# A change to a kernel

A Trainium2 kernel in raw Bass. Each change is traced through the code before it is run; then its result is given, and at the end why.

## The inputs

From the reference program:

~~~python
kernel_name = 'mk_macaron_d1_jaxref_r8_a7ddfe'
_drawn_inputs = setup_inputs
def setup_inputs(seed: int=0):
    np.random.seed(seed)
    _w = jnp.asarray
    def _L0_attn_setup():
        import jax, jax.numpy as jnp
        import numpy as np
        H = 32
        DN = 128
        DR = 64
        DV = 128
        DQ = DN + DR
        HID = 512
        NEG_INF = -1e+30
        key = jax.random.key(seed)
        k0, k1, k2, k3 = jax.random.split(key, 4)
        B, S = (4, 128)
        hidden_states = jax.random.normal(k0, (B, S, HID), dtype=jnp.float32)
        wq = jax.random.normal(k1, (HID, H * DQ), dtype=jnp.float32) * 0.02
        wkv = jax.random.normal(k2, (HID, H * (DN + DV) + DR), dtype=jnp.float32) * 0.02
        wo = jax.random.normal(k3, (H * DV, HID), dtype=jnp.float32) * 0.02
        return {'hidden_states': hidden_states, 'wq': wq, 'wkv': wkv, 'wo': wo}
    _L0_attn_in = _L0_attn_setup()
    def _L0_ffn_setup():
        import jax, jax.numpy as jnp
        import numpy as np
        BATCH, SEQ, D = (2, 256, 512)
        K, TOPK, RANK = (64, 16, 16)
        ALPHA = 32.0
        SCALING = ALPHA / RANK
        key = jax.random.key(seed)
        k1, k2, k3, k4 = jax.random.split(key, 4)
        x = jax.random.normal(k1, (BATCH, SEQ, D), dtype=jnp.float32)
        A = jax.random.normal(k2, (K, RANK, D), dtype=jnp.float32) * 0.02
        B = jax.random.normal(k3, (K, D, RANK), dtype=jnp.float32) * 0.02
        Wr = jax.random.normal(k4, (K, D), dtype=jnp.float32) * 0.02
        return {'x': x, 'A': A, 'B': B, 'Wr': Wr}
    _L0_ffn_in = _L0_ffn_setup()
    _d = {'L0_attn_hidden_states': _L0_attn_in['hidden_states'], 'L0_attn_wq': _L0_attn_in['wq'], 'L0_attn_wkv': _L0_attn_in['wkv'], 'L0_attn_wo': _L0_attn_in['wo'], 'L0_ffn_A': _L0_ffn_in['A'], 'L0_ffn_B': _L0_ffn_in['B'], 'L0_ffn_Wr': _L0_ffn_in['Wr']}
    _x0 = _d['L0_attn_hidden_states']
    _d['L0_attn_hidden_states'] = jax.random.normal(jax.random.fold_in(jax.random.key(seed), 1), (4, 256, 512), dtype=_x0.dtype)
    del _x0
    return _d
def setup_inputs(seed=0):
    import zlib
    import numpy as np
    out = dict(_drawn_inputs(seed))
    spreads = {}
    factors = {'L0_attn_wq': 4.189, 'L0_ffn_A': 2.73, 'L0_ffn_Wr': 2.896}
    for name, (base, spread) in spreads.items():
        noise = np.random.default_rng([zlib.crc32(name.encode()), seed]).standard_normal(out[name].shape)
        drawn = base * np.exp(spread * noise) if base else spread * noise
        out[name] = jnp.asarray(drawn.astype(out[name].dtype))
    for name, factor in factors.items():
        out[name] = (out[name] * factor).astype(out[name].dtype)
    return out
~~~

## The kernel

This version passes the check below. Parts that the changes do not touch are left out, as marked.

~~~python
from contextlib import ExitStack
import concourse.bass as bass
from concourse import mybir
F32 = mybir.dt.float32
F32R = mybir.dt.float32r
ALU = mybir.AluOpType
ACT = mybir.ActivationFunctionType
P = 128
D = 512
KD = D // P
TOKENS = 1024
NT = TOKENS // P
SEQ = 256
HALF = TOKENS // 2
TH = NT // 2
HEADS = 32
DH = 128
PAIRS = HEADS // 2
EXPERTS = 64
RANK = 16
TOPK = 16
KR = EXPERTS * RANK
NR = KR // P
UPW = EXPERTS + KR
WARM = 10
DC = 4
CHUNKS = ((0, 384), (384, 768), (768, UPW))
FIRST = ((0, 384), (384, UPW))
HEAD = (0, 1, 1, 0)
B11, B21, B12, B22, T1, T2, T3, N4 = range(8)
S3, A11, A12, A22, S1, S2, S4 = range(7)
A21 = S3
# ... lines 33 to 35 left out
V_WEIGHT = (A11, A12, S2, S3, A22, S1, S4)
V_TOKEN = (B11, B21, T2, T3, N4, T1, B22)
V_ACC = (0, 2, 5, 6)
# ... lines 39 to 45 stand in the diff
KEPT = (B22, B11, B21, T3, T1, T2, N4)
OG = PAIRS // 2
OGROUPS = 7 * OG
# ... lines 49 to 54 stand in the diff
TAKEN = -3.0e38
BIG = 3.0e38
def build_macaron(nc, x_in, up_w, down_w, wqk, wv, wo, out):
    ctx = ExitStack()
    with ctx:
        base = 2048
        where = {}
        def place(name, shape, dtype, at=None):
            nonlocal base
            size = 4
            for n in shape[1:]:
                size *= n
            off = base if at is None else at
            if at is None:
                base += -(-size // 32) * 32
            where[name] = off
            return nc.alloc_sbuf_tensor_at(name, shape, dtype, offset=off)
        x = place("x", [P, NT, D], F32)
# ... lines 73 to 78 left out
        ring0 = place("ring0", [P, 2, 2, D], F32R)
        stage = {g: place(f"stage_w{g}", [P, 7, 2 * DH], F32) for g in "qk"}
        upT_hi = place("upT_hi", [P, KD, UPW], F32R)
        upT_lo = place("upT_lo", [P, KD, UPW], F32R)
        downT_hi = place("downT_hi", [P, NR, D], F32R)
        downT_lo = place("downT_lo", [P, NR, D], F32R)
        v = place("v", [P, 2, 2, 2, 2 * DH], F32R)
        v_raw = place("v_raw", [P, 2, 2, 2 * DH], F32)
        s1 = place("s1", [P, HALF], F32)
        s2 = place("s2", [P, HALF], F32)
        s7 = {g: place(f"s7{g}", [P, HALF], F32) for g in "qk"}
        xa = place("xa", [P, D], F32)
# ... lines 91 to 110 left out
        at = where["upT_hi"]
# ... lines 112 to 117 left out
        at = where["downT_hi"]
# ... lines 119 to 126 left out
        hT_hi = place("hT_hi", [P, NR, P], F32R, at=where["v"])
        hT_lo = place("hT_lo", [P, NR, P], F32R, at=where["v"] + 4 * NR * P)
        hg = place("hg", [P, KR], F32, at=where["v_raw"])
        xT_hi = place("xT_hi", [P, KD, P], F32R, at=where["s7q"])
        xT_lo = place("xT_lo", [P, KD, P], F32R, at=where["s7k"])
        xn = place("xn", [P, D], F32, at=where["s2"])
        xT1_hi = place("xT1_hi", [P, KD, P], F32R, at=where["s1"])
        xT1_lo = place("xT1_lo", [P, KD, P], F32R, at=where["xa"])
        stage_v = [place("stage_v0", [P, 7, 2, D], F32, at=where["wq_hi"]),
                   place("stage_v1", [P, 7, 2, D], F32, at=where["upT_hi"] + 16 * D)]
        ring = [ring0, place("ring1", [P, 2, 2, D], F32R, at=where["upT_hi"])]
        at = where["upT_hi"] + 16 * D + 56 * D
        ring.append(place("ring2", [P, 2, 2, D], F32R, at=at))
        vs2 = place("vs2", [P, TH, D], F32, at=at + 16 * D)
        vs17 = place("vs17", [P, TH, D], F32, at=where["s1"])
        out_hl = [place("out_hl0", [P, 2, 2, 2, 2 * DH], F32R, at=at + 32 * D),
                  place("out_hl1", [P, 2, 2, 2, 2 * DH], F32R, at=where["v"])]
        out_raw = [place("out_raw0", [P, 2, 2, 2 * DH], F32, at=at + 48 * D),
                   place("out_raw1", [P, 2, 2, 2 * DH], F32, at=where["v_raw"])]
        keep_v = nc.dram_tensor("keep_v", [PAIRS, 2, 2, P, 2 * 2 * DH], F32, kind="Internal").ap()
        keep_vraw = nc.dram_tensor("keep_vraw", [PAIRS, 2, 2, P, 2 * DH], F32, kind="Internal").ap()
        half1_raw = place("half1_raw", [P, 2, 2, HALF], F32, at=where["xc_lo"] + 4 * 2 * HALF * B12)
        comb_raw = place("comb_raw", [P, 4, 2, HALF], F32, at=where["xc_lo"] + 4 * 2 * HALF * T1)
# ... lines 150 to 158 stand in the diff
        for i, a in enumerate((early, at, at + slot, at + 3 * slot)):
            o_hi.append(place(f"o_hi{i}", [P, 2, HALF], F32R, at=a))
            o_lo.append(place(f"o_lo{i}", [P, 2, HALF], F32R, at=a + slot // 2))
            o_raw.append(place(f"o_raw{i}", [P, 2, HALF], F32, at=a + slot // 2))
        for i, a in enumerate((at + 4 * slot, at + 5 * slot, at + 2 * slot)):
            ow_hi.append(place(f"ow_hi{i}", [P, 4, 2 * P], F32R, at=a))
            ow_lo.append(place(f"ow_lo{i}", [P, 4, 2 * P], F32R, at=a + slot // 2))
            ow_raw.append(place(f"ow_raw{i}", [P, 4, 2 * P], F32, at=a + slot // 2))
        csum = [place("csum0", [P, HALF], F32, at=at + 6 * slot), place("csum1", [P, HALF], F32, at=where["xa"])]
        os17 = place("os17", [P, 2, HALF], F32, at=where["v"])
        os2 = place("os2", [P, 2, HALF], F32, at=where["v"] + 8 * HALF)
        keep_o = {b: nc.dram_tensor(f"keep_o{b}", [PAIRS, P, HALF], F32, kind="Internal").ap() for b in KEPT}
# ... lines 171 to 174 left out
        downT2_hi = place("downT2_hi", [P, NR, D], F32R, at=where["xc_hi"])
        downT2_lo = place("downT2_lo", [P, NR, D], F32R, at=where["xc_hi"] + 4 * NR * D)
        keep_up = [nc.dram_tensor(f"keep_up{i}", [P, KD * UPW], F32, kind="Internal").ap() for i in range(2)]
        keep_down = [nc.dram_tensor(f"keep_down{i}", [P, NR * D], F32, kind="Internal").ap() for i in range(2)]
# ... lines 179 to 185 left out
        names = """x0_loaded x1_loaded xr_loaded up0_loaded up1_loaded up2_loaded up3_loaded
# ... lines 187 to 194 left out
            kept upagain_loaded downagain_loaded comb_step comb_hi comb_split
# ... lines 196 to 199 left out
            qx_ready kx_ready qy_ready ky_ready q_snap k_snap q_sum k_sum
            scores_ready smax_ready exp_done rinv_ready p_ready pT_ready pT_hi_done pT_split
            q_hi_done q_split q22_split k_hi_done k_split k22_split
# ... lines 203 to 209 stand in the diff
        down_loaded = [s[f"down{c}_loaded"] for c in range(DC)]
        def down_chunk(tensor, c):
            return tensor[:, c * NR // DC:(c + 1) * NR // DC, :].rearrange("p k n -> p (k n)")
        def wait_alone(eng, sem, value):
            if not isinstance(value, int):
                value = eng.to_reg(value)
                eng.wait_ge(s["half_ready"], 1)
            eng.wait_ge(sem, value)
        def mm3(dst, a_hi, a_lo, b_hi, b_lo, first, last, onto=False):
            nc.tensor.matmul(dst, a_hi, b_lo, start=first, stop=False, skip_group_check=onto)
            nc.tensor.matmul(dst, a_lo, b_hi, start=False, stop=False, skip_group_check=onto)
            return nc.tensor.matmul(dst, a_hi, b_hi, start=False, stop=last, skip_group_check=onto)
# ... lines 222 to 226 left out
        def pe_ffn_up_first(pe):
            pe.wait_ge(s["xT_split"], 1)
            for k in range(KD):
                if k == KD - 1:
                    pe_ffn_transpose(pe, 1)
                for c, (a, b) in enumerate(CHUNKS):
# ... lines 233 to 236 left out
                    last = mm3(ub[c][:, 0:b - a], xT_hi[:, k, :], xT_lo[:, k, :],
                               upT_hi[:, k, a:b], upT_lo[:, k, a:b], k == 0, k == KD - 1)
                    if k == KD - 1:
                        last.then_inc(s["up_ready"], 1)
        def pe_ffn_up(pe, n, entry=False):
            pe.wait_ge(s["xT_split"], n + 1)
            for c, (a, b) in enumerate(CHUNKS):
# ... lines 244 to 268 left out
        def pe_ffn_down(pe, n, dst=fb, first=False, last_tile=False, again=False):
# ... lines 270 to 292 left out
        def pe_m1(pe, g, p):
# ... lines 294 to 296 left out
            product(g, acc[g], A11, B11, False).then_inc(s[f"{g}x_ready"], 1)
        def pe_m2(pe, g, p):
# ... lines 299 to 302 left out
            product(g, yz, A12, B21, False).then_inc(s[f"{g}y_ready"], 1)
        def pe_m6(pe, g, p):
            pe.wait_ge(s[f"{g}_snap"], 3 * p + 1)
            product(g, acc[g], S2, T2, True).then_inc(s[f"{g}x_ready"], 1)
        def pe_m7(pe, g, p, free=None):
# ... lines 308 to 311 left out
            product(g, yz, S3, T3, False).then_inc(s[f"{g}y_ready"], 1)
        def pe_m4(pe, g, p):
            pe.wait_ge(s[f"{g}_snap"], 3 * p + 3)
            product(g, yz, A22, N4, True).then_inc(s[f"{g}y_ready"], 1)
        def pe_m5(pe, g, p):
            pe.wait_ge(s[f"{g}_snap"], 3 * p + 2)
            product(g, acc[g], S1, T1, True).then_inc(s[f"{g}x_ready"], 1)
        def pe_m3(pe, g, p):
            pe.wait_ge(s[f"w{g}_split"], 2 * p + 2)
            pe.wait_ge(s[f"{g}_sum"], 3 * p + 3)
            product(g, acc[g], S4, B22, True).then_inc(s[f"{g}x_ready"], 1)
# ... lines 323 to 334 left out
        def pe_v(pe, g, i, c):
# ... lines 336 to 363 left out
            cols = slice(c * P, (c + 1) * P)
# ... lines 365 to 372 left out
        def pe_o(pe, m, c):
            i, g = divmod(m, OG)
            if c == 0:
                if m % 2 == 0:
                    pe.wait_ge(s["wo_split"], m // 2 + 1)
                pe.wait_ge(s["o_split"], m + 1)
                if g == 0:
                    if i == 0:
                        pe.wait_ge(s["k_split"], 3 * PAIRS)
                    elif i == 1:
                        pe.wait_ge(s["pT_split"], 8 * PAIRS)
# ... lines 384 to 396 left out
            for a in range(2):
                cols = slice(a * P, (a + 1) * P)
# ... lines 399 to 402 left out
        def pe_back(pe, r):
            if r == 0:
                pe.wait_ge(s["av_copied"], 4 * PAIRS)
            else:
                pe.wait_ge(s["ct_added"], r)
            if r % 2 == 0:
                if r < 6:
                    pe.wait_ge(s["o_sum"], r + 2)
                else:
                    pe.wait_ge(s["o_c12"], 2)
            for k in range(2):
                t = 2 * (r % 2) + k
                for a in range(2):
                    last = nc.tensor.transpose(ct[:, (2 * k + a) * P:(2 * k + a + 1) * P],
                                               csum[a][:, t * P:(t + 1) * P], ident[:])
            last.then_inc(s["ct_ready"], 1)
        def pe_scores(pe, p, j):
# ... lines 420 to 425 left out
            for b in range(2):
                nc.tensor.matmul(sp[b][:, 0:P], raw["q"][:, j, b * P:(b + 1) * P],
                                 raw["k"][:, j, b * P:(b + 1) * P], start=True, stop=True)
                mm3(sp[b][:, P:3 * P], hi["q"][:, j, b * P:(b + 1) * P],
                    lo_t["q"][:, j, b * P:(b + 1) * P], hi["k"][:, j, b * SEQ:(b + 1) * SEQ],
                    lo_t["k"][:, j, b * SEQ:(b + 1) * SEQ], True, True).then_inc(s["scores_ready"], 1)
# ... lines 432 to 439 left out
        def pe_attend(pe, p, j):
# ... lines 441 to 448 left out
            cols = slice(head * DH, (head + 1) * DH)
# ... lines 450 to 517 left out
        def act_att_transposed_half1(act, t, src=lb):
            cols = slice((t - TH) * P, (t - TH + 1) * P)
# ... lines 520 to 522 left out
            act_copy(xc_hi[:, B12:B22 + 1, :, cols].rearrange("p i k t -> p (i k) t"),
                     src[:, :].rearrange("p (k t) -> p k t", k=KD)).then_inc(s["xaT_hi_done"], 1)
        def act_combined(act, t):
            cols = slice((t - TH) * P, (t - TH + 1) * P)
            act.wait_ge(s["comb_step"], 6 * (t - TH + 1))
            act_copy(xc_hi[:, T1:N4 + 1, :, cols].rearrange("p i k t -> p (i k) t"),
                     comb_raw[:, :, :, cols].rearrange("p i k t -> p (i k) t")).then_inc(s["comb_hi"], 1)
# ... lines 530 to 544 left out
        def act_rounded(g, i, src):
            act_copy(raw[g][:, i, :].rearrange("p (b t) -> p b t", b=2), first_blocks(src))
            act_copy(unit_tile(hi, g, i), to_split(src, g)).then_inc(s[f"{g}_hi_done"], 1)
        def act_snap1(act, g, p):
# ... lines 549 to 553 left out
            act_copy(s1[:, :], acc[g][:, :]).then_inc(s[f"{g}_snap"], 1)
        def act_snap2(act, g, p):
# ... lines 556 to 560 left out
            act_copy(s2[:, :], acc[g][:, :]).then_inc(s[f"{g}_snap"], 1)
# ... lines 562 to 584 left out
        def wait_stored(eng, g, block, c):
            uses = 2 * g + block // 2
            if uses > 0:
                eng.wait_ge(s[f"stored{block % 2}_{c}"], 32 * uses)
        def act_v_weight(act, n):
# ... lines 590 to 597 left out
            if V_WEIGHT[i] in (S1, S2, S3, S4):
                act.wait_ge(s["v_weight_sum"], 4 * g + {S1: 1, S2: 2, S3: 3, S4: 4}[V_WEIGHT[i]])
            act_copy(ring[n % SLOTS][:, 0, :, :], stage_v[min(g, 1)][:, V_WEIGHT[i], :, :]).then_inc(s["v_weight_hi"], 1)
        def act_v_snap(act, g, i, c):
            name, dst = {0: ("v_snap1", vs17), 2: ("v_snap2", vs2), 3: ("v_snap7", vs17)}[i]
# ... lines 603 to 609 left out
            act_copy(dst[:, c, :], v_bank(i, c)[:, :]).then_inc(s[name], 1)
# ... lines 611 to 716 left out
                    act_c21(act, "k", p + 1)
                else:
                    act_c12(act, "k", p + 1)
# ... lines 720 to 749 stand in the diff
            act_copy(o_hi[n][:, :, :].rearrange("p c n -> p (c n)"),
                     o_raw[n][:, :, :].rearrange("p c n -> p (c n)")).then_inc(s["o_hi_s"], 1)
        def act_o_snap(act, name, dst, i):
            act.wait_ge(s["o_used"], OG * (i + 1))
            for a in range(2):
                act_copy(dst[:, a, :], (oacc if i in O_ACC else oyz)[a][:, :]).then_inc(s[name], 1)
        def act_output(act):
            for m in range(7, OGROUPS):
# ... lines 758 to 768 left out
            act.wait_ge(s["o_used"], OGROUPS)
            for a in range(2):
                act_copy(csum[a][:, :], oacc[a][:, :]).then_inc(s["o_c12"], 1)
        def lo(dst, src, hi):
            return nc.vector.tensor_tensor(dst, src, hi.bitcast(F32), ALU.subtract)
        def dve_stats(dve, n, which, src):
            stats, var = (s["stats_a"], s["var_a"]) if which == 0 else (s["stats_b"], s["var_b"])
            nc.vector.bn_stats(st[which][:, :], src).then_inc(stats, 1)
            wait_alone(dve, stats, n + 1)
            nc.vector.bn_aggr(mv[which][:, :], st[which][:, :]).then_inc(var, 1)
        def dve_normalise(dve, n, which, src):
            dst, root, done = ((xn, s["rstd_a"], s["xn_ready"]) if which == 0
                               else (xa, s["rstd_b"], s["xa_ready"]))
            dve.wait_ge(root, n + 1)
            nc.vector.tensor_scalar(dst[:, :], src, mv[which][:, 0:1], rstd[which][:, :],
                                    ALU.subtract, ALU.mult).then_inc(done, 1)
        def dve_ffn_transposed(dve, n, xT_hi=xT_hi, xT_lo=xT_lo):
            dve.wait_ge(s["xT_hi_done"], n + 1)
            lo(xT_lo[:, :, :].rearrange("p k t -> p (k t)"), tb[:, :],
# ... lines 788 to 793 left out
        def dve_att_transposed_half1(dve, t):
            h = t - TH
            cols = slice(h * P, (h + 1) * P)
# ... lines 797 to 802 left out
            nc.vector.tensor_tensor(t1, b12, f32(xc_hi, B11), ALU.subtract).then_inc(s["comb_step"], 1)
            nc.vector.tensor_tensor(t3, b22, b12, ALU.subtract).then_inc(s["comb_step"], 1)
            dve.wait_ge(s["comb_step"], n + 1)
            nc.vector.tensor_tensor(t1, t1, f32(xc_lo, B11), ALU.subtract).then_inc(s["comb_step"], 1)
            dve.wait_ge(s["comb_step"], n + 3)
            nc.vector.tensor_tensor(t2, b22, t1, ALU.subtract).then_inc(s["comb_step"], 1)
            dve.wait_ge(s["comb_step"], n + 4)
            nc.vector.tensor_tensor(n4, f32(xc_hi, B21), t2, ALU.subtract).then_inc(s["comb_step"], 1)
            lo(xc_lo[:, B12:B22 + 1, :, cols].rearrange("p i k t -> p (i k) t"),
               half1_raw[:, :, :, cols].rearrange("p i k t -> p (i k) t"),
               xc_hi[:, B12:B22 + 1, :, cols].rearrange("p i k t -> p (i k) t")).then_inc(s["xaT_split"], 1)
            dve.wait_ge(s["comb_step"], n + 5)
            nc.vector.tensor_tensor(n4, n4, f32(xc_lo, B21), ALU.add).then_inc(s["comb_step"], 1)
        def dve_combined(dve, t):
            cols = slice((t - TH) * P, (t - TH + 1) * P)
            dve.wait_ge(s["comb_hi"], t - TH + 1)
            lo(xc_lo[:, T1:N4 + 1, :, cols].rearrange("p i k t -> p (i k) t"),
               comb_raw[:, :, :, cols].rearrange("p i k t -> p (i k) t"),
               xc_hi[:, T1:N4 + 1, :, cols].rearrange("p i k t -> p (i k) t")).then_inc(s["comb_split"], 1)
# ... lines 822 to 855 left out
        def dve_combine(dve, n, row, src=fb):
            dve.wait_ge(s["down_ready"], n + 1)
            dve.wait_ge(s["ginv_ready"], n + 1)
            nc.vector.scalar_tensor_tensor(row, src[:, :], ginv[:, :], row,
                                           ALU.mult, ALU.add).then_inc(s["combined"], 1)
# ... lines 861 to 864 left out
        def dve_softmax_max(dve, u, j):
            sp = sps[j % 2]
            for b in range(2):
                wait_alone(dve, s["scores_ready"], 2 * u + b + 1)
# ... lines 869 to 884 left out
        def dve_low(dve, g, p, i, src):
            dve.wait_ge(s[f"{g}_hi_done"], 4 * p + i + 1)
            lo(unit_tile(lo_t, g, i), to_split(src, g), unit_tile(hi, g, i)).then_inc(s[f"{g}_split"], 1)
        def dve_c11_sum(dve, g, p):
            dve.wait_ge(s[f"{g}y_ready"], 3 * p + 1)
            wait_alone(dve, s[f"{g}_snap"], 3 * p + 1)
            nc.vector.tensor_tensor(yz[:, :], yz[:, :], s1[:, :], ALU.add).then_inc(s[f"{g}_sum"], 1)
# ... lines 892 to 894 left out
        def dve_c21_sum(dve, g, p):
            dve.wait_ge(s[f"{g}y_ready"], 3 * p + 3)
            wait_alone(dve, s[f"{g}_snap"], 3 * p + 2)
            nc.vector.tensor_tensor(yz[:, :], yz[:, :], s2[:, :], ALU.add).then_inc(s[f"{g}_sum"], 1)
# ... lines 899 to 901 left out
        def dve_c22(dve, g, p):
            dve.wait_ge(s[f"{g}x_ready"], 4 * p + 3)
            wait_alone(dve, s[f"{g}_snap"], 3 * p + 3)
            nc.vector.tensor_tensor(s7[g][:, :], acc[g][:, :], s7[g][:, :], ALU.add).then_inc(s[f"{g}_sum"], 1)
        def dve_c12(dve, g, p):
            dve_low(dve, g, p, 3, acc[g][:, :])
        def dve_v_sum(dve, g, block, c):
# ... lines 909 to 913 left out
            if c % 2 == 0:
                dst = v_src(block, c)
            else:
                wait_stored(dve, g, block, c)
                dst = out_plain(block, c)
            nc.vector.tensor_tensor(dst, a, b, ALU.add).then_inc(s["v_sum"], 1)
        def dve_v_low(dve, g, block, c):
            dve.wait_ge(s["v_hi_done"], low_count(g, block, c))
            lo(out_high(block, c, 1), v_src(block, c), out_high(block, c, 0)).then_inc(s["v_low"], 1)
# ... lines 923 to 936 left out
        def dve_prob_transposed(dve, u, j):
            sp = sps[j % 2]
            for b in range(2):
                dve.wait_ge(s["pT_hi_done"], 2 * u + b + 1)
                lo(pT_lo[:, b, :], sp[b][:, 0:2 * P], pT_hi[:, b, :]).then_inc(s["pT_split"], 1)
# ... lines 942 to 981 left out
                elif j == 3:
                    dve_c12(dve, "k", p + 1)
# ... lines 984 to 1005 stand in the diff
            dve.wait_ge(s[("o_snap1", "o_snap7", "o_snap2")[block]], 2)
            if block > 0:
                dve.wait_ge(s["ct_ready"], 2 * block)
            for a in range(2):
                nc.vector.tensor_tensor(csum[a][:, :], (oacc if i in O_ACC else oyz)[a][:, :],
                                        (os2 if block == 2 else os17)[:, a, :], ALU.add).then_inc(s["o_sum"], 1)
        def dve_back(dve, r):
            t = (4, 0, 4, 0)[r // 2] + 2 * (r % 2)
            cols = slice(0, 2 * P) if r // 2 in (0, 3) else slice(2 * P, D)
            dve.wait_ge(s["ct_ready"], r + 1)
            nc.vector.tensor_tensor(x[:, t:t + 2, cols], ct[:, :].rearrange("p (t n) -> p t n", t=2),
# ... lines 1017 to 1036 stand in the diff
                    dve_o_weight(dve, m // 2)
                dve_o_tokens(dve, m)
            dve_ffn_transposed(dve, NT)
        def pool_rstd(pool, n, which):
# ... lines 1041 to 1043 left out
            nc.gpsimd.tensor_scalar(ve[which][:, :], mv[which][:, 1:2], EPS, 1.0, ALU.add,
# ... lines 1045 to 1048 left out
        def pool_split(pool, hi, lo_, raw, hi_done, hi_count, done):
            nc.gpsimd.tensor_copy(hi, raw).then_inc(hi_done, 1)
            pool.wait_ge(hi_done, hi_count)
            nc.gpsimd.tensor_tensor(lo_, raw, hi.bitcast(F32), ALU.subtract).then_inc(done, 1)
# ... lines 1053 to 1058 left out
        def pool_t3(pool, p):
            pool_att(pool, p, T3, "comb_t3", B22, B12, ALU.subtract, (("av_copied", 4 * p + 2),))
        def pool_t1_t2(pool, p):
            pool_att(pool, p, T1, "comb_t1", B12, B11, ALU.subtract, (("av_copied", 4 * p + 3),))
            pool_att(pool, p, T2, "comb_t2", T3, B11, ALU.add, (("comb_t3", p + 1),))
        def pool_n4(pool, p):
            pool_att(pool, p, N4, "comb_n4", B21, T2, ALU.subtract, (("av_copied", 4 * p + 4), ("comb_t2", p + 1)))
        def pool_w_operands(pool, g, p):
            pool.wait_ge(s[f"w{g}_loaded"], 16 * (p + 1))
            n, t = 4 * p, stage[g]
            def add(out, a, b, op, after):
# ... lines 1070 to 1072 left out
            add(S1, A21, A22, ALU.add, 0)
# ... lines 1074 to 1076 left out
        def pool_w_split(pool, g, p, part):
# ... lines 1078 to 1082 left out
            if not isinstance(p, int) or p > 0:
                wait_alone(pool, s[f"{g}x_ready"], 4 * p - 1 + part)
# ... lines 1085 to 1088 left out
        V_SUMS = ((S1, A21, A22, ALU.add, 0), (S2, S1, A11, ALU.subtract, 1),
                  (S3, A11, A21, ALU.subtract, 0), (S4, A12, S2, ALU.subtract, 2))
        def pool_v_sum(pool, g, n, slices=1):
            t = stage_v[min(g, 1)]
            dst, a, b, op, after = V_SUMS[n]
# ... lines 1094 to 1163 left out
        def pool_c22(pool, g, p):
            pool.wait_ge(s[f"{g}_hi_done"], 4 * p + 3)
            nc.gpsimd.tensor_tensor(unit_tile(lo_t, g, 2), to_split(s7[g][:, :], g),
                                    unit_tile(hi, g, 2).bitcast(F32), ALU.subtract).then_inc(s[f"{g}22_split"], 1)
        def pool_pair(pool, p, first=False, last_w=False, final=False):
# ... lines 1169 to 1181 left out
                pool_n4(pool, p)
                return
            pool_c22(pool, "q", p + 1)
# ... lines 1185 to 1199 stand in the diff
                          att_tile(op)).then_inc(s[f"kept_o{op}"], 16)
        def load_tokens(sp_, m):
            i, g = divmod(m, OG)
            op, n = O_TOKEN[i], m % O_SLOTS
            if m >= O_SLOTS:
                sp_.wait_ge(s["o_used"], m - O_SLOTS + 1)
            elif m == 1:
                sp_.wait_ge(s["kx_ready"], 4 * PAIRS)
            last = g == OG - 1
            sp_.wait_ge(s[f"kept_o{op}"], 16 * min(2 * g + 2, LAST))
            count = 1 if last else 2
            sp_.dma_start(o_raw[n][:, 0:count, :],
                          keep_o[op][2 * g:2 * g + count, :, :].rearrange("c p n -> p c n")).then_inc(s[f"o_loaded{n}"], 16)
            if last:
                sem, value = {B22: ("av_copied", 4 * LAST + 1), B11: ("av_copied", 4 * LAST + 3),
                              B21: ("av_copied", 4 * PAIRS), T3: ("comb_t3", PAIRS), T1: ("comb_t1", PAIRS),
                              T2: ("comb_t2", PAIRS), N4: ("comb_n4", PAIRS)}[op]
                sp_.wait_ge(s[sem], value)
                sp_.dma_start(o_raw[n][:, 1, :], att_tile(op)).then_inc(s[f"o_loaded{n}"], 16)
        def load_wo_first(sp_, k):
# ... lines 1220 to 1227 stand in the diff
                              keep_v[bass.ds(p, 1), half, b, :, :].rearrange("o p n -> (o p) n")).then_inc(s[f"v{half}_loaded"], 16)
                sp_.dma_start(v_raw[:, half, b, :],
                              keep_vraw[bass.ds(p, 1), half, b, :, :].rearrange("o p n -> (o p) n")).then_inc(s[f"v{half}_loaded"], 16)
# ... lines 1231 to 1233 left out
        def store_v(sp_, g, block):
            row, half = V_BLOCKS[block]
            for c in range(TH):
# ... lines 1237 to 1242 left out
                for h in range(2):
                    pair = 4 * g + 2 * row + h
                    if c % 2 == 0:
                        dst, src = keep_v[pair, half, c // 2], out_hl[block % 2][:, c // 2, h, :, :].rearrange("p l n -> p (l n)").bitcast(F32)
                    else:
                        dst, src = keep_vraw[pair, half, c // 2], out_raw[block % 2][:, c // 2, h, :]
                    sp_.dma_start(dst, src).then_inc(s[f"stored{block % 2}_{c}"], 16)
# ... lines 1250 to 1252 left out
        def load_pair(sp_, p, first=False, last=0, final=False):
# ... lines 1254 to 1275 left out
        def _(sync):
# ... lines 1277 to 1287 left out
            for i, t in enumerate((upT_hi, upT_lo)):
                sync.dma_start(keep_up[i], t[:, :, :].rearrange("p k n -> p (k n)").bitcast(F32)).then_inc(s["kept"], 16)
            sync.wait_ge(s["down_split"], DC)
            for i, t in enumerate((downT_hi, downT_lo)):
                sync.dma_start(keep_down[i], t[:, :, :].rearrange("p k n -> p (k n)").bitcast(F32)).then_inc(s["kept"], 16)
# ... lines 1293 to 1317 left out
            with sync.Fori(1, PAIRS - 3) as p:
                load_pair(sync, p)
            load_pair(sync, PAIRS - 3, last=1)
            load_tokens(sync, 0)
# ... lines 1322 to 1348 stand in the diff
            with sync.Fori(0, NT // 2) as t:
                sync.wait_ge(s["combined"], NT + NT // 2 + 1 + t)
                sync.dma_start(out[bass.ds(t, 1), :, :].rearrange("o p d -> (o p) d"), xt(t)).then_inc(s["out_stored"], 16)
            sync.wait_ge(s["out_stored"], 16 * NT)
        @block.gpsimd
        def _(pool):
# ... lines 1355 to 1369 left out
            for c in range(DC):
                pool.wait_ge(s["down_hi"], c + 1)
                nc.gpsimd.tensor_tensor(down_chunk(downT_lo, c), down_chunk(downT_raw, c),
                                        down_chunk(downT_hi, c).bitcast(F32),
                                        ALU.subtract).then_inc(s["down_split"], 1)
# ... lines 1375 to 1406 left out
            pool_pair(pool, 0, first=True)
            with pool.Fori(1, PAIRS - 2) as p:
# ... lines 1409 to 1415 stand in the diff
        def _(pe):
            pe.wait_ge(s["warm_zeroed"], 1)
# ... lines 1418 to 1427 left out
            pe_ffn_down(pe, 0, dst=ub[0], first=True)
# ... lines 1429 to 1452 left out
            pe_att_transpose(pe, NT - 1, dst=vyz[3])
# ... lines 1454 to 1483 left out
            pe_pair(pe, 0, first=True)
            with pe.Fori(1, PAIRS - 1) as p:
# ... lines 1486 to 1502 stand in the diff
            pe_back(pe, 7)
            pe_ffn_down(pe, NT, again=True)
# ... lines 1505 to 1513 left out
            pe_ffn_down(pe, 2 * NT - 1, dst=lb, last_tile=True, again=True)
        @block.scalar
        def _(act):
            act.wait_ge(up_loaded[0], 16)
            for part in range(2):
                a, b = FIRST[part]
                act_copy(upT_hi[:, 0, a:b], upT_raw[:, 0, a:b]).then_inc(s["up_hi"], 1)
                if part == 0:
                    act_ffn_transposed(act, 0)
            for k in range(1, KD):
                act.wait_ge(up_loaded[k], 16)
                act_copy(upT_hi[:, k, :], upT_raw[:, k, :]).then_inc(s["up_hi"], 1)
# ... lines 1526 to 1598 left out
        def _(dve):
# ... lines 1600 to 1602 left out
            for part, (a, b) in enumerate(FIRST):
                dve.wait_ge(s["up_hi"], part + 1)
                nc.vector.tensor_tensor(upT_lo[:, 0, a:b], upT_raw[:, 0, a:b], upT_hi[:, 0, a:b].bitcast(F32),
                                        ALU.subtract).then_inc(s["up_split"], 1)
                if part == 0:
                    dve_ffn_transposed(dve, 0)
            for k in range(1, KD):
                dve.wait_ge(s["up_hi"], k + 2)
                nc.vector.tensor_tensor(upT_lo[:, k, :], upT_raw[:, k, :], upT_hi[:, k, :].bitcast(F32),
                                        ALU.subtract).then_inc(s["up_split"], 1)
# ... lines 1613 to 1617 left out
            def step(t, n, att=True, last=False, early=False, stats=True, half1=False, combined=None, opening=False,
                     src=ub, down=fb, at=xt):
# ... lines 1620 to 1708 left out
def kernel(L0_attn_hidden_states, L0_attn_wq, L0_attn_wkv, L0_attn_wo, L0_ffn_A, L0_ffn_B, L0_ffn_Wr):
# ... lines 1710 to 1714 left out
    wq, wkv, wo = (np.asarray(v) for v in (L0_attn_wq, L0_attn_wkv, L0_attn_wo))
# ... lines 1716 to 1733 left out
~~~

## The check

Each version is built for the chip and then run in the instruction-level simulator with its race detector on. The run must end, and the outputs must be finite and agree with the reference within bounds. A version can fail by a data race, a semaphore race, a deadlock, NaN or inf, wrong values, a read of memory that it has not written, or a refusal by the build. The simulator fills memory that was never written with NaN and refuses most reads of bytes that still belong to an earlier tile.

## Change 1, to the kernel above

~~~diff
--- before.py
+++ after.py
@@ -39,7 +39,6 @@
 V_FIRST = (0, 1, 3)
 V_BLOCKS = ((0, 0), (1, 0), (1, 1), (0, 1))
 SLOTS = 3
-O_WEIGHT = (A11, A12, S2, S3, S1, A22, S4)
 O_TOKEN = (B11, B21, T2, T3, T1, N4, B22)
 O_ACC = (0, 2, 4, 6)
 O_FIRST = (0, 1, 3)
@@ -49,6 +48,10 @@
 O_SLOTS = 4
 W_SLOTS = 3
 LAST = PAIRS - 1
+WO_LOADS = {1: ("a11", 2), 2: ("a11", 3), 3: ("a11", 0), 4: ("a11", 1), 5: ("a12", 0), 6: ("a12", 1), 7: ("a21", 0),
+            8: ("a22", 0), 9: ("a12", 2), 10: ("a21", 1), 11: ("a22", 1), 12: ("a12", 3), 13: ("a21", 2),
+            14: ("a22", 2), 15: ("a21", 3), 16: ("a22", 3)}
+PIECES = tuple(WO_LOADS.values())
 EPS = 1e-5
 SCALE = float(128 + 64) ** -0.5
 MASKED = -1e30
@@ -150,9 +153,10 @@
         downT_raw = place("downT_raw", [P, NR, D], F32, at=where["xc_hi"] + 4 * 2 * HALF * T1)
         upT_raw = place("upT_raw", [P, KD, UPW], F32, at=where["xc_lo"] + 4 * 2 * HALF * B12)
         wo_raw = place("wo_raw", [P, 4, PAIRS, 2 * P], F32, at=where["xc_hi"])
-        wo_s1 = place("wo_s1", [P, PAIRS, 2 * P], F32, at=where["upT_hi"])
-        WO = {A11: wo_raw[:, 0, :, :], A21: wo_raw[:, 1, :, :], A12: wo_raw[:, 2, :, :], A22: wo_raw[:, 3, :, :],
-              S1: wo_s1[:, :, :], S2: wo_raw[:, 0, :, :], S4: wo_raw[:, 2, :, :]}
+        wo_s3 = place("wo_s3", [P, PAIRS, 2 * P], F32, at=where["upT_hi"])
+        WO = {"a11": wo_raw[:, 0, :, :], "a21": wo_raw[:, 1, :, :], "a12": wo_raw[:, 2, :, :], "a22": wo_raw[:, 3, :, :],
+              "s1": wo_raw[:, 1, :, :], "s2": wo_raw[:, 0, :, :], "s3": wo_s3[:, :, :], "s4": wo_raw[:, 2, :, :]}
+        O_OPERAND = ("a11", "a12", "s2", "s3", "s1", "a22", "s4")
         slot = 2 * 2 * P * 16
         at = where["wq_hi"]
         o_hi, o_lo, o_raw, ow_hi, ow_lo, ow_raw = [], [], [], [], [], []
@@ -203,7 +207,7 @@
             av_ready av_copied comb_t3 comb_t1 comb_t2 comb_n4
             kept_o0 kept_o1 kept_o2 kept_o3 kept_o4 kept_o5 kept_o6 kept_o7
             o_loaded0 o_loaded1 o_loaded2 o_loaded3 o_hi_s o_split o_used
-            wo_first0 wo_first1 wo_a11 wo_a21 wo_a22 wo_a12 wo_hi_s wo_split wo_s1_s wo_s3_s wo_s2_s wo_s4_s
+            wo_first0 wo_first1 wo_piece0 wo_piece1 wo_piece2 wo_piece3 wo_hi_s wo_split wo_s1_s wo_s3_s wo_s2_s wo_s4_s
             o_snap1 o_snap2 o_snap7 o_sum o_c12 ct_ready ct_added""".split()
         s = {n: ctx.enter_context(nc.semaphore(n)) for n in names}
         up_loaded = [s[f"up{k}_loaded"] for k in range(KD)]
@@ -720,30 +724,27 @@
         def o_weight_src(k):
             i, h = divmod(k, 4)
             if k < 2:
-                return ow_raw[k][:, :, :]
-            return (WO[O_WEIGHT[i]] if O_WEIGHT[i] != S3 else wo_raw[:, 1, :, :])[:, 4 * h:4 * h + 4, :]
+                return ow_raw[k][:, :, :].rearrange("p c n -> p (c n)")
+            return wo_rows(O_OPERAND[i], h)
+        def wait_piece(eng, name, h):
+            n = PIECES.index((name, h))
+            eng.wait_ge(s[f"wo_piece{n % 4}"], 16 * (n // 4 + 1))
+        def wo_rows(op, h):
+            return WO[op][:, 4 * h:4 * h + 4, :].rearrange("p c n -> p (c n)")
         def act_o_weight(act, k):
             i, h = divmod(k, 4)
             if k < 2:
                 act.wait_ge(s[f"wo_first{k}"], 16)
-            elif i == 0:
-                act.wait_ge(s["wo_a11"], 16)
-            elif i == 1:
-                act.wait_ge(s["wo_a12"], 16)
-            elif i == 2:
-                act.wait_ge(s["wo_s2_s"], h + 1)
-            elif i == 3:
-                act.wait_ge(s["wo_s3_s"], h + 1)
-            elif i == 4:
-                act.wait_ge(s["wo_s1_s"], h + 1)
-            elif i == 6:
-                act.wait_ge(s["wo_s4_s"], h + 1)
+            elif i in (0, 1, 5):
+                wait_piece(act, O_OPERAND[i], h)
+            else:
+                act.wait_ge(s[f"wo_{O_OPERAND[i]}_s"], h + 1)
             if k >= W_SLOTS:
                 act.wait_ge(s["o_used"], 2 * (k - W_SLOTS) + 2)
             elif k == 2:
                 act.wait_ge(s["kx_ready"], 4 * PAIRS)
             act_copy(ow_hi[k % W_SLOTS][:, :, :].rearrange("p c n -> p (c n)"),
-                     o_weight_src(k).rearrange("p c n -> p (c n)")).then_inc(s["wo_hi_s"], 1)
+                     o_weight_src(k)).then_inc(s["wo_hi_s"], 1)
         def act_o_tokens(act, m):
             act.wait_ge(s[f"o_loaded{m % O_SLOTS}"], o_loaded_count(m))
             n = m % O_SLOTS
@@ -984,22 +985,28 @@
         def dve_o_weight(dve, k):
             n = k % W_SLOTS
             dve.wait_ge(s["wo_hi_s"], k + 1)
-            lo(ow_lo[n][:, :, :].rearrange("p c n -> p (c n)"), o_weight_src(k).rearrange("p c n -> p (c n)"),
+            lo(ow_lo[n][:, :, :].rearrange("p c n -> p (c n)"), o_weight_src(k),
                ow_hi[n][:, :, :].rearrange("p c n -> p (c n)")).then_inc(s["wo_split"], 1)
         def dve_o_tokens(dve, m):
             n = m % O_SLOTS
             dve.wait_ge(s["o_hi_s"], m + 1)
             lo(o_lo[n][:, :, :].rearrange("p c n -> p (c n)"), o_raw[n][:, :, :].rearrange("p c n -> p (c n)"),
                o_hi[n][:, :, :].rearrange("p c n -> p (c n)")).then_inc(s["o_split"], 1)
-        def wo_rows(op, h):
-            t = wo_raw[:, 1, :, :] if op in (A21, S3) else WO[op]
-            return t[:, 4 * h:4 * h + 4, :].rearrange("p c n -> p (c n)")
+        def dve_o_s3(dve, h):
+            for a in ("a11", "a21"):
+                wait_piece(dve, a, h)
+            if h == 0:
+                dve.wait_ge(s["scores_ready"], 8 * PAIRS)
+            nc.vector.tensor_tensor(wo_rows("s3", h), wo_rows("a11", h), wo_rows("a21", h), ALU.subtract).then_inc(s["wo_s3_s"], 1)
         def dve_o_s2(dve, h):
             dve.wait_ge(s["wo_s3_s"], h + 1)
-            nc.vector.tensor_tensor(wo_rows(S2, h), wo_rows(S1, h), wo_rows(A11, h), ALU.subtract).then_inc(s["wo_s2_s"], 1)
+            wait_piece(dve, "a22", h)
+            nc.vector.tensor_tensor(wo_rows("s2", h), wo_rows("a22", h), wo_rows("s3", h), ALU.subtract).then_inc(s["wo_s2_s"], 1)
+        def dve_o_s1(dve, h):
+            nc.vector.tensor_tensor(wo_rows("s1", h), wo_rows("a21", h), wo_rows("a22", h), ALU.add).then_inc(s["wo_s1_s"], 1)
         def dve_o_s4(dve, h):
             dve.wait_ge(s["wo_s2_s"], h + 1)
-            nc.vector.tensor_tensor(wo_rows(S4, h), wo_rows(A12, h), wo_rows(S2, h), ALU.subtract).then_inc(s["wo_s4_s"], 1)
+            nc.vector.tensor_tensor(wo_rows("s4", h), wo_rows("a12", h), wo_rows("s2", h), ALU.subtract).then_inc(s["wo_s4_s"], 1)
         def dve_o_sum(dve, block):
             i = (1, 4, 5)[block]
             dve.wait_ge(s["o_used"], OG * (i + 1))
@@ -1017,20 +1024,24 @@
                                     x[:, t:t + 2, cols], ALU.add).then_inc(s["ct_added"], 1)
         def dve_output(dve):
             for m in range(7, OGROUPS):
-                if m in (9, 11, 13, 15):
-                    dve_o_s2(dve, (m - 9) // 2)
+                if m in (13, 15, 17, 20):
+                    dve_o_s3(dve, (13, 15, 17, 20).index(m))
+                elif m in (14, 16, 18, 21):
+                    dve_o_s2(dve, (14, 16, 18, 21).index(m))
                 elif m in (25, 27, 29, 31):
-                    dve_o_s4(dve, (m - 25) // 2)
+                    dve_o_s1(dve, (m - 25) // 2)
+                elif m in (33, 35, 37, 39):
+                    dve_o_s4(dve, (m - 33) // 2)
                 elif m in (19, 43, 51):
                     dve_o_sum(dve, {19: 0, 43: 1, 51: 2}[m])
-                elif m in (22, 24, 46, 48):
-                    dve_back(dve, {22: 0, 24: 1, 46: 2, 48: 3}[m])
-                elif m == 52:
+                elif m in (23, 24, 47, 48):
+                    dve_back(dve, {23: 0, 24: 1, 47: 2, 48: 3}[m])
+                elif m == 53:
                     dve_back(dve, 4)
-                elif m == 53:
+                elif m == 54:
                     dve.wait_ge(s["ct_added"], 5)
                     dve_stats(dve, NT, 0, xt2(0))
-                elif m == 54:
+                elif m == 55:
                     dve_normalise(dve, NT, 0, xt2(0))
                     dve_back(dve, 5)
                 if m % 2 == 0:
@@ -1185,15 +1196,6 @@
             if not last_w:
                 pool_w_split(pool, "q", p + 2, 1)
             pool_c22(pool, "k", p + 1)
-        def pool_wo_sums(pool):
-            pool.wait_ge(s["wo_a21"], 16)
-            pool.wait_ge(s["wo_a22"], 16)
-            pool.wait_ge(s["wo_a11"], 16)
-            pool.wait_ge(s["scores_ready"], 8 * PAIRS)
-            for h in range(4):
-                nc.gpsimd.tensor_tensor(wo_rows(S1, h), wo_rows(A21, h), wo_rows(A22, h), ALU.add).then_inc(s["wo_s1_s"], 1)
-                pool.wait_ge(s["wo_s1_s"], h + 1)
-                nc.gpsimd.tensor_tensor(wo_rows(S3, h), wo_rows(A11, h), wo_rows(A21, h), ALU.subtract).then_inc(s["wo_s3_s"], 1)
         def store_att(sp_, p, op, sem, count):
             sp_.wait_ge(s[sem], count)
             sp_.dma_start(keep_o[op][bass.ds(p, 1), :, :].rearrange("o p n -> (o p) n"),
@@ -1220,8 +1222,35 @@
             sp_.wait_ge(s["wq_split" if k == 0 else "wk_split"], 2 * PAIRS)
             sp_.dma_start(ow_raw[k][:, :, :].rearrange("p c n -> p (c n)"),
                           wo[0][:, k * 8 * P:(k + 1) * 8 * P]).then_inc(s[f"wo_first{k}"], 16)
-        def load_wo(sp_, n, name):
-            sp_.dma_start(wo_raw[:, n, :, :].rearrange("p c n -> p (c n)"), wo[n]).then_inc(s[name], 16)
+        def load_wo(sp_, name, h):
+            n = ("a11", "a21", "a12", "a22").index(name)
+            i = PIECES.index((name, h))
+            if i >= 4:
+                sp_.wait_ge(s[f"wo_piece{i % 4}"], 16 * (i // 4))
+            sp_.dma_start(wo_raw[:, n, 4 * h:4 * h + 4, :].rearrange("p c n -> p (c n)"),
+                          wo[n][:, h * 8 * P:(h + 1) * 8 * P]).then_inc(s[f"wo_piece{i % 4}"], 16)
+        def load_beside(sp_, m):
+            if m in WO_LOADS:
+                load_wo(sp_, *WO_LOADS[m])
+            if 20 <= m < 28:
+                k, a = divmod(m - 20, 2)
+                load_again(sp_, upT_lo[:, k, :], keep_up[1][:, k * UPW:(k + 1) * UPW], "upagain_loaded", a)
+            elif 32 <= m < 40:
+                if m == 32:
+                    sp_.wait_ge(s["wo_split"], 16)
+                k, a = divmod(m - 32, 2)
+                load_again(sp_, upT_hi[:, k, :], keep_up[0][:, k * UPW:(k + 1) * UPW], "upagain_loaded", a)
+            elif m >= 40:
+                if m == 40:
+                    sp_.wait_ge(s["wo_s4_s"], 4)
+                    sp_.wait_ge(s["wo_split"], 20)
+                i, k = divmod(m - 40, 8)
+                load_again(sp_, (downT2_hi, downT2_lo)[i][:, k, :], keep_down[i][:, k * D:(k + 1) * D], "downagain_loaded")
+        def load_again(sp_, dst, src, name, part=None):
+            if part is not None:
+                cols = slice(part * UPW // 2, (part + 1) * UPW // 2)
+                dst, src = dst[:, cols], src[:, cols]
+            sp_.dma_start(dst.bitcast(F32), src).then_inc(s[name], 16)
         def load_v(sp_, p, half):
             for b in range(2):
                 sp_.dma_start(v[:, half, b, :, :].rearrange("p l n -> p (l n)").bitcast(F32),
@@ -1322,27 +1351,13 @@
             load_wo_first(sync, 0)
             load_pair(sync, PAIRS - 2, last=2)
             load_wo_first(sync, 1)
-            load_tokens(sync, 1)
-            load_wo(sync, 0, "wo_a11")
-            load_tokens(sync, 2)
-            load_tokens(sync, 3)
+            for m in range(1, 4):
+                load_tokens(sync, m)
+                load_beside(sync, m)
             load_pair(sync, LAST, final=True)
-            load_wo(sync, 1, "wo_a21")
-            load_wo(sync, 3, "wo_a22")
-            for m in range(4, 7):
+            for m in range(4, OGROUPS):
                 load_tokens(sync, m)
-            load_wo(sync, 2, "wo_a12")
-            for m in range(7, OGROUPS):
-                load_tokens(sync, m)
-                if m == 4 * OG:
-                    sync.wait_ge(s["wo_split"], 16)
-                    sync.wait_ge(s["wo_s4_s"], 4)
-                    for i, t in enumerate((downT2_hi, downT2_lo)):
-                        sync.dma_start(t[:, :, :].rearrange("p k n -> p (k n)").bitcast(F32), keep_down[i]).then_inc(s["downagain_loaded"], 16)
-                elif m == 5 * OG:
-                    sync.wait_ge(s["wo_split"], 20)
-                    for i, t in enumerate((upT_hi, upT_lo)):
-                        sync.dma_start(t[:, :, :].rearrange("p k n -> p (k n)").bitcast(F32), keep_up[i]).then_inc(s["upagain_loaded"], 16)
+                load_beside(sync, m)
             with sync.Fori(0, NT // 2) as t:
                 sync.wait_ge(s["combined"], NT + 1 + t)
                 sync.dma_start(out[bass.ds(t + NT // 2, 1), :, :].rearrange("o p d -> (o p) d"), xt(t + NT // 2)).then_inc(s["out_stored"], 16)
@@ -1409,7 +1424,6 @@
                 pool_pair(pool, p)
             pool_pair(pool, PAIRS - 2, last_w=True)
             pool_pair(pool, LAST, final=True)
-            pool_wo_sums(pool)
             with pool.Fori(0, NT) as t:
                 pool_rstd(pool, t + NT, 0)
         @block.tensor
@@ -1486,17 +1500,17 @@
                 pe_pair(pe, p)
             pe_pair(pe, LAST, final=True)
             for m in range(7, OGROUPS):
-                if m in (18, 20, 42, 44, 49, 51):
-                    pe_back(pe, {18: 0, 20: 1, 42: 2, 44: 3, 49: 4, 51: 5}[m])
-                elif m == 54:
+                if m in (19, 21, 43, 45, 50, 52):
+                    pe_back(pe, {19: 0, 21: 1, 43: 2, 45: 3, 50: 4, 52: 5}[m])
+                elif m == 55:
                     pe_ffn_transpose(pe, NT)
                 pe_o(pe, m, 0)
                 pe_o(pe, m, 1)
-            pe.wait_ge(s["upagain_loaded"], 32)
+            pe.wait_ge(s["upagain_loaded"], 16 * 16)
             pe_ffn_up(pe, NT, entry=True)
             pe_ffn_transpose(pe, NT + 1)
             pe_back(pe, 6)
-            pe.wait_ge(s["downagain_loaded"], 32)
+            pe.wait_ge(s["downagain_loaded"], 16 * 16)
             pe_ffn_gated_transpose(pe, NT)
             pe_ffn_up(pe, NT + 1)
             pe_ffn_transpose(pe, NT + 2)
~~~

### Trace

1. The diff, hunk by hunk.
 - Constants: `O_WEIGHT` goes; `WO_LOADS` gives 16 `wo` pieces to m = 1..16; `PIECES` fixes their order.
 - Placement: `wo_s1` at `upT_hi` becomes `wo_s3`; s1 now lies in `wo_raw[1]`, s2 in `wo_raw[0]`, s4 in `wo_raw[2]`.
 - Semaphores: `wo_a11..wo_a12` become `wo_piece0..3`.
 - ScalarE: `act_o_weight` waits per piece.
 - VectorE: new `dve_o_s3`, `dve_o_s1`; s2 recomputed; `dve_output` reschedules sums and `dve_back`.
 - GpSimd: `pool_wo_sums` removed.
 - Sync: `load_wo` by quarter, `load_beside`, `load_again`; reloads of upT and downT2 in pieces.
 - PE: `pe_back` and the NT transpose move one m later; reload waits become 256.

2. Algebra. s3 = a11 − a21; s2 = a22 − s3 = a21 + a22 − a11, the former S1 − A11; s1 = a21 + a22; s4 = a12 − s2. `O_OPERAND` keeps the order of the removed `O_WEIGHT`. The values match.

3. Piece shapes. `wo[n][:, h*8*P:(h+1)*8*P]` has 1024 columns and `wo_raw[:, n, 4*h:4*h+4, :]` has 4·256 = 1024. The index order a11, a21, a12, a22 equals the old 0, 1, 2, 3. Half rows of upT are 1088/2 = 544, and 4 k × 2 halves × 2 tensors make 16 DMAs. downT2 takes m = 40..55, i = 0, 1 and k = 0..7, again 16. Both waits of 16·16 = 256 are totals.

4. Can two pieces on one semaphore mix? Index 4 (a12,0) uses `wo_piece0` and first waits 16·(4//4) = 16; index 12 (a21,2) waits 48. The Trainium skill warns, on the DMA page, that two transfers in flight on one semaphore can meet a wait early. Here the preceding transfer on that semaphore has reached its full count before the next is issued, so 16·(n//4+1) names one event. The reload semaphores have many transfers in flight, but only the grand total is awaited.

5. Does any `wo` piece land earlier over live xc data? a11,2 at m=1 follows `sp_.wait_ge(s["kx_ready"], 4 * PAIRS)`, as before. a21 and a22 come after `load_pair(sync, LAST, final=True)`, later than before. a12,0 moves from after tokens 6 to after tokens 5. It overlays the low part of B11, whose `mm3` also reads the high part that a11 overlays under the kx_ready wait; `load_tokens(5)` adds o_used ≥ 2. PE matmuls complete in program order, so this closes.

6. s3, first writer of `upT_hi`. At m=13 the wait `scores_ready, 8 * PAIRS` precedes h=0, and later h follow on the same engine. a11,0 was issued at m=3, a21,0 at m=7; the last, h=3 at m=20, needs a21,3 from m=15. All producers precede.

7. s2 overwrites a11. The other readers of `wo_raw[0]` are weights k=2 and 3; k=0 and 1 read `ow_raw`. `dve_o_weight` waits `wo_hi_s` before its own read, so ScalarE is past a11 h=2,3 before m=18; VectorE's own reads of them come before the s3 sums, whose increment `wo_s3_s` `dve_o_s2` awaits. The s3 read is covered by `dve.wait_ge(s["wo_s3_s"], h + 1)`, and a22 by `wait_piece`. No open access.

8. s1 overwrites a21 at m=25..31 without its own wait. a21 was awaited in s3 and a22 in s2, both on this engine; s3 was the other reader of a21, and s2 waited for its completion. The same-address in-place add is elementwise. s4 at m=33..39 overwrites a12; weights k=4..7 were split by m=14, and `wo_s2_s` is awaited. The low split of s1 follows ScalarE's `wo_s1_s` wait through `wo_hi_s`, so read-after-write is ordered.

9. Are sums ready in time, or is there a cycle? s2(0..3) stand at m = 14, 16, 18, 21; weights k=8..11 at m = 16, 18, 20, 22. s3 ends at 20 for k=12 at 24; s1 at 31 for k=16 at 32; s4 at 39 for k=24 at 48. The tightest is s2(3) before k=11. ScalarE's `act_output` loop body is left out; at the same m it would have issued tokens 21 first, and VectorE needs only tokens 20. `act_o_weight(11)` also waits o_used ≥ 18, so no printed cycle appears.

10. PE against VectorE. `pe_back(0)` before `pe_o(19)` needs `dve_o_sum(0)` at m=19, hence tokens 18, whose load needs o_used ≥ 15; PE has 19. `pe_back(2)` at 43 needs tokens 42, load ≥ 39. `pe_back(3)` at 45 needs `ct_added` 3, from VectorE m=47, tokens 46 at o_used ≥ 43; PE has 45. `pe_back(4)` at 50 needs sum 51, tokens 50 at ≥ 47. `pe_back(5)` at 52 needs VectorE m=53, tokens 52 at ≥ 49. The transpose at 55 needs normalise at 55, tokens 54 at ≥ 51; PE has 55. Every wait is met. GpSimd now reaches `pool_rstd` sooner, which needs only the statistics.

11. upT_lo reloaded at m=20..27, formerly 40. What held those bytes? `wo_s3` is 16384 bytes inside upT_hi's 4·1088·4 = 17408, so it does not reach upT_lo. The overlays at `upT_hi` (lines 112 to 117) are left out. Any operand of scores or attend there is covered: `load_tokens(20)` waits o_used ≥ 17, a PE increment after the last pair, and PE completes in order. Could an `att_tile` lie there, read directly at m=31 or 39? The former version reloaded all of upT before the direct reads of N4 and B22 at m=47 and 55, so those tiles at least lie elsewhere; nothing printed puts the others in upT_lo.

12. upT_hi reload at m=32 waits `wo_split` 16: k=15 is the last reader of s3, and s2 read s3 earlier on VectorE. k=15 splits at m=30, so sync does not starve the pipe. The Trainium skill gives VectorE a strict FIFO queue.

13. downT2 overlays `wo_raw[0]` (s2) and `wo_raw[1]` (s1): 16384 bytes each. The m=40 waits, `wo_s4_s` 4 and `wo_split` 20, cover s4's read of s2 and k=16..19. VectorE reaches both by m=39 with tokens already issued.

14. Build matters. New operands are F32 SBUF tensors on VectorE, legal there. Four semaphores replace four, and `wo_s3` has `wo_s1`'s size. No printed line still uses `O_WEIGHT` or a removed semaphore.

15. Weighing. No certain fault was found. The riskiest new access is the early write of upT_lo at m=20, closed for attention operands by `sp_.wait_ge(s["o_used"], m - O_SLOTS + 1)` behind PE order. Residual doubt is a left-out overlay or ScalarE's order around k=11. The forecast is a pass.

Verdict before the run: it passes the check (chance of passing: 83 in 100).

### Result

The version passed the check. It also gave the right result on a Trainium2 chip.

## Why change 1 passed

A near version failed with a data race:

~~~text
RaceCondition: Single-core race (core 0)
READ(wo_raw_128) without proper synchronization with prior op WRITE(downT2_hi_155) that updates downagain_loaded to 48, but this READ only waited on downagain_loaded >= 32. The prior op is SDMA packets on HWDGE queue of SP (qSPDynamicHW) engines 0,1,2,3,4,5,6,7,8,9,10,11,12,13,14,15 (#479 on engine 0).
Prior Instruction I-747 :  SP DMACopy out=[dt.float32@downT2_hi_155_set+1024:[[4096, 128], [1, 512]]] in=[dt.float32@keep_down0_set+1024:[[4096, 128], [1, 512]]] queue=qSPDynamicHW mode=Copy oob_is_err=True cce_op=AluOpType.bypass single_packet=False ant_dge_precooked=True  update:S[downagain_loaded]+=16
[cut]
~~~

From that version to this one:

~~~diff
--- before.py
+++ after.py
@@ -1236,14 +1236,15 @@
                 k, a = divmod(m - 20, 2)
                 load_again(sp_, upT_lo[:, k, :], keep_up[1][:, k * UPW:(k + 1) * UPW], "upagain_loaded", a)
-            elif 32 <= m < 40 or 48 <= m < 56:
-                i, k = (0, m - 32) if m < 40 else (1, m - 48)
+            elif 32 <= m < 40:
                 if m == 32:
-                    sp_.wait_ge(s["wo_s4_s"], 1)
+                    sp_.wait_ge(s["wo_split"], 16)
+                k, a = divmod(m - 32, 2)
+                load_again(sp_, upT_hi[:, k, :], keep_up[0][:, k * UPW:(k + 1) * UPW], "upagain_loaded", a)
+            elif m >= 40:
+                if m == 40:
+                    sp_.wait_ge(s["wo_s4_s"], 4)
+                    sp_.wait_ge(s["wo_split"], 20)
+                i, k = divmod(m - 40, 8)
                 load_again(sp_, (downT2_hi, downT2_lo)[i][:, k, :], keep_down[i][:, k * D:(k + 1) * D], "downagain_loaded")
-            elif 40 <= m < 48:
-                if m == 40:
-                    sp_.wait_ge(s["wo_split"], 16)
-                k, a = divmod(m - 40, 2)
-                load_again(sp_, upT_hi[:, k, :], keep_up[0][:, k * UPW:(k + 1) * UPW], "upagain_loaded", a)
         def load_again(sp_, dst, src, name, part=None):
             if part is not None:
~~~

The access at stake is the reload of `downT2_hi`, which the kernel before the change issued whole at m = 32 behind all four s4 sums. Its 16384 bytes start at `where["xc_hi"]`, the same place as `wo_raw[:, 0, :, :]`, which holds s2 until `dve_o_s4` has read it. Reload piece k covers elements 512k to 512k+511; row block h of s2 covers 1024h to 1024h+1023, so pieces 2h and 2h+1 overwrite block h.

This version waits at m == 40 for `s["wo_s4_s"], 4`, so all four s4 sums, placed at m = 33, 35, 37 and 39, have read s2. `s["wo_split"], 20` adds the splits of k = 16 to 19, which read s1 under `downT2_lo`. The sums do not depend on a later load, so the wait is met.

The near version started the `downT2_hi` loads at m == 32 behind `s["wo_s4_s"], 1`, which frees block 0 only. Its message names `downT2_hi_155_set+1024` and an update to 48: the third piece, k = 2, on block 1. The cut message does not name the reader; likely it is the s4 sum for h = 1. The deciding rule, from code and message, is that a count frees only the blocks whose readers it covers. The Trainium skill says likewise that semaphores, not independent engines, give order.

The trace in hindsight. The forecast was right. Step 13 decided it: it found the overlay on s2 and s1 and named both waits at m == 40, though without testing a smaller count. The recounted piece waits (16 and 48), the 17408 bytes of `upT_hi` and both 256 totals hold. Step 11 asks about direct tile reads "at m=31 or 39" and leaves out m=23, T2, which also follows the first `upT_lo` reload; it rests on left-out overlays. Step 5 rests on an unprinted adjacency of `xc_hi` and `xc_lo`, and step 9 on the left-out ScalarE loop. The pass settles these doubts for the simulator, and the chip run gave the right result.

To carry over. When a whole-buffer reload is cut into pieces and its waits are changed, match each piece's bytes to the operand blocks still to be read there, and check that the awaited count covers the last reader of every block, not just the first.
